# A change to a kernel

A Trainium2 kernel in raw Bass. Each change is traced through the code before it is run; then its result is given, and at the end why.

## The inputs

From the reference program:

~~~python
kernel_name = 'mk_vit_tower_d2_tok_img768_r4_a18938'
~~~

The reference program's inputs, by name, type and shape:

~~~text
x: float32 [64, 96, 96, 3]
L0_tok_gamma: float32 [3840]
L0_tok_beta: float32 [3840]
L0_tok_W: float32 [3840, 192]
L0_tok_b: float32 [192]
L0_attn_W_qkv: float32 [12, 16, 48]
L0_attn_b_qkv: float32 [12, 48]
L0_attn_W_out: float32 [192, 192]
L0_attn_b_out: float32 [192]
L0_ffn_qkv_w: float32 [192, 2304]
L0_ffn_qkv_b: float32 [2304]
L0_ffn_q_norm_w: float32 [64]
L0_ffn_q_norm_b: float32 [64]
L0_ffn_k_norm_w: float32 [64]
L0_ffn_k_norm_b: float32 [64]
L0_ffn_wg_w: float32 [192, 10]
L0_ffn_wg0_w: float32 [192, 2]
L0_ffn_wg1_w: float32 [192, 2]
L0_ffn_proj_w: float32 [768, 192]
L0_ffn_proj_b: float32 [192]
L1_attn_w_qkv: float32 [2304, 192]
L1_attn_w_out: float32 [192, 768]
L1_attn_b_out: float32 [192]
L1_attn_scale: float32 [12]
L1_ffn_w1: float32 [12, 192]
L1_ffn_w2: float32 [3072, 12]
L1_ffn_w_mfc: float32 [3072, 192]
L1_ffn_w_proj: float32 [192, 3072]
~~~

## The kernel

This version passes the check below. Parts that the changes do not touch are left out, as marked.

~~~python
from contextlib import ExitStack
import numpy as np
import concourse.bass as bass
from concourse import mybir
F32 = mybir.dt.float32
F32R = mybir.dt.float32r
BF16 = mybir.dt.bfloat16
U32 = mybir.dt.uint32
ALU = mybir.AluOpType
ACT = mybir.ActivationFunctionType
AX = mybir.AxisListType
IMAGES, SIDE, CHANNELS, PATCH = 64, 96, 3, 16
DIM, HEADS = 192, 12
PER_SIDE = SIDE // PATCH
TOKENS = PER_SIDE * PER_SIDE
GROUP_IMAGES = 3
GT = GROUP_IMAGES * TOKENS
# ... lines 18 to 21 left out
GROUPS = 22
# ... lines 23 to 26 left out
WSIZE = WIN * WROW
KT = WIN // 2
SHIFTS = 5
FEATS = PATCH * PATCH * CHANNELS * SHIFTS
LO = 64
HID = 3072
HT = HID // 128
TOPK = 768
GATES = 14
MASKED = -1.0e30
# ... lines 37 to 39 left out
def build_in(nc, ins, out, ctx):
    def sem(name):
        return ctx.enter_context(nc.semaphore(name))
    base = (nc.sbuf_base + 63) // 64 * 64
    top = nc.sbuf_usable_end // 64 * 64
    class Plan:
        def __init__(self, at):
            self.at = (at + 31) // 32 * 32
        def __call__(self, name, shape, dtype=F32):
            size = int(np.prod(shape[1:])) * (2 if dtype == BF16 else 4)
            t = nc.alloc_sbuf_tensor_at(name, shape, dtype, offset=self.at)
            self.at = (self.at + size + 31) // 32 * 32
            assert self.at <= top, (name, self.at, top)
            return t
    fixed = Plan(base)
    h = fixed("h", [GT, GROUPS_LAID, DIM])
    ident = fixed("ident", [128, 128])
    ones = fixed("ones", [128, 128])
# ... lines 58 to 60 left out
    other = fixed("other", [128, 4 * GT], BF16)
    head_scale = fixed("head_scale", [128, 12])
    qk_affine = fixed("qk_affine", [128, 4])
# ... lines 64 to 66 left out
    oD = fixed("oD", [128, 6, DIM])
    out_bias = fixed("out_bias", [GT, 2, DIM])
    region = fixed.at
    QC = 2304 + GATES
    QD = 2304
    weights_at = (top - (4 * 4 * (QC + QD) + 64 * 10)) // 64 * 64
# ... lines 73 to 78 stand in the diff
    bank = [ctx.enter_context(nc.psum_tensor(f"bank{i}", [128, 512], F32)) for i in range(8)]
# ... lines 80 to 86 stand in the diff
        eng.wait_ge(done, block_engines * (phases.index(name) + 1))
    pA = phase_tokenizer(nc, ctx, sem, Plan(region), bank, h, ident, ones, loaded, weights_at)
    prep = weight_prep(nc, sem, Plan(staging_at), loaded, splitC, splitD)
    common = dict(nc=nc, sem=sem, bank=bank, h=h, ident=ident, ones=ones, owner=owner, other=other)
# ... lines 91 to 98 stand in the diff
    @block.sync
    def _(sp):
        for dst, name in ((ident, "ident"), (owner_f, "owner"), (other_f, "other")):
# ... lines 102 to 104 left out
        for dst, name in ((oB[:, :, :], "oB"), (oC[:, :, :], "oC"), (oD[:, :, :], "oD"),
                          (out_bias[:, :, :], "out_bias"), (head_scale[:, :], "head_scale"),
                          (qk_affine[:, :], "qk_affine")):
            sp.dma_start(dst, ins[name]).then_inc(loaded["small"], 16)
        phase_end(sp, "A")
# ... lines 110 to 120 stand in the diff
        pe.wait_ge(loaded["const"], 48)
        pA.tensor(pe)
        phase_end(pe, "A")
        pe.wait_ge(loaded["wB"], 16)
        pe.wait_ge(loaded["small"], 96)
        pe.wait_ge(cast_done, 2)
        B.tensor(pe)
        phase_end(pe, "B")
        C.tensor(pe)
# ... lines 130 to 139 stand in the diff
        act.preload_act_table_set("natural_log_exp_and_others")
        pA.scalar(act)
        phase_end(act, "A")
        act.wait_ge(loaded["small"], 96)
        B.scalar(act, beside=prep.scalar)
        phase_end(act, "B")
        C.scalar(act)
# ... lines 147 to 156 stand in the diff
        dve.memset(ones[:, :], 1.0).then_inc(pA.ones_set, 1)
        dve.wait_ge(loaded["const"], 48)
        dve.tensor_copy(owner[:, :], owner_f[:, :]).then_inc(cast_done, 1)
        dve.tensor_copy(other[:, :], other_f[:, :]).then_inc(cast_done, 1)
# ... lines 161 to 163 left out
        B.vector(dve, beside=prep.vector)
        phase_end(dve, "B")
        C.vector(dve)
# ... lines 167 to 176 stand in the diff
        pA.gpsimd(pool)
        phase_end(pool, "A")
        prep.gpsimd(pool)
        phase_end(pool, "B")
        C.gpsimd(pool)
# ... lines 182 to 191 stand in the diff
        pass
    p = A()
# ... lines 194 to 196 left out
    count = plan("A_count", [GT, WSIZE])
# ... lines 198 to 218 left out
    def load(sp, ins):
        sp.dma_start(xraw[0][:, :], ins["x"][0]).then_inc(slot_load[0], 16)
        sp.dma_start(count[:, :], ins["count"]).then_inc(loaded["tokc"], 16)
        sp.dma_start(gb[:, :, :], ins["tok_gb"]).then_inc(loaded["tokw"], 16)
        sp.dma_start(tok_b[:, :], ins["tok_b"]).then_inc(loaded["tokw"], 16)
        for k in range(SHIFTS):
            sp.dma_start(w5[:, k], ins["tok_w"][:, k]).then_inc(loaded["tokw"], 16)
            if k == 1:
                sp.dma_start(xraw[1][:, :], ins["x"][1]).then_inc(slot_load[1], 16)
        for c in range(2, CHUNKS):
            sp.wait_ge(s_xn, PER_SIDE * (c - 1))
            sp.wait_ge(s_sq, PER_SIDE * (c - 1))
            sp.dma_start(xraw[c % 2][:, :], ins["x"][c]).then_inc(slot_load[c % 2], 16)
# ... lines 232 to 377 left out
    p.load, p.vector, p.scalar, p.gpsimd, p.tensor = load, vector, scalar, gpsimd, tensor
# ... lines 379 to 391 left out
    def load(sp, ins):
        sp.wait_ge(s_zero, 1)
        sp.dma_start(raw0[:, :], ins["wC"][0:128, :]).then_inc(loaded["rawC"], 16)
        sp.dma_start(raw1[0:LO, :], ins["wC"][128:192, :]).then_inc(loaded["rawC"], 16)
        sp.dma_start(raw1[LO:128, :], ins["wC"][128:192, :]).then_inc(loaded["rawC"], 16)
        sp.dma_start(rawb[64:65, :], ins["wC"][192:193, :]).then_inc(loaded["rawC"], 16)
        sp.dma_start(rawb[96:97, :], ins["wC"][192:193, :]).then_inc(loaded["rawC"], 16)
        sp.wait_ge(s_lo, 3)
        sp.dma_start(raw0[:, 0:QD], ins["wD"][0:128, :]).then_inc(loaded["rawD"], 16)
        sp.dma_start(raw1[0:LO, 0:QD], ins["wD"][128:192, :]).then_inc(loaded["rawD"], 16)
        sp.dma_start(raw1[LO:128, 0:QD], ins["wD"][128:192, :]).then_inc(loaded["rawD"], 16)
# ... lines 403 to 407 left out
        t, lo, hi = centred[n]
# ... lines 409 to 456 left out
    p.load, p.vector, p.scalar, p.gpsimd = load, vector, scalar, gpsimd
    return p
def nth(g, per, k):
    return g * per + k + 1
def after(eng, s, count):
    if count > 0:
        eng.wait_ge(s, count)
def attention_buffers(plan, limit, end):
# ... lines 465 to 467 left out
    two = range(2)
    b.stats = [plan(f"t_stats{s}", [GT, 6]) for s in two]
# ... lines 470 to 477 stand in the diff
    b.v = [plan(f"t_v{s}", [GT, 768 + GATES]) for s in range(4)]
    b.ss = [plan(f"t_ss{s}", [GT, 128]) for s in two]
    b.lg = [plan(f"t_lg{s}", [GT, 128]) for s in two]
# ... lines 481 to 485 left out
    b.oT = plan("t_oT", [128, 6, GT])
    b.nmax = plan("t_nmax", [GT, HEADS])
    b.rsum = plan("t_rsum", [GT, HEADS])
    b.rinv = plan("t_rinv", [GT, HEADS])
# ... lines 490 to 492 left out
    b.top = [plan(f"t_top{s}", [GT, 8]) for s in two]
    b.pick = [plan(f"t_pick{s}", [GT, 8]) for s in two]
    b.gone = [plan(f"t_gone{s}", [GT, 16]) for s in two]
    b.gs = [plan(f"t_gs{s}", [GT, 16]) for s in two]
    assert plan.at <= limit, (plan.at, limit)
# ... lines 498 to 512 stand in the diff
        self.rows = 32 if small else 64
        self.per_tile = 128 // self.rows
# ... lines 515 to 528 stand in the diff
        names = ("stats mv log rstd xf T Tev xh xl Q Qev sq ss norm qn S max exp rinv rg pn PV PVev "
                 "O h hb kev gate_d gate_a init").split()
        absent = {"B": "xh xl sq ss norm qn rg hb kev gate_d gate_a", "C": "kev", "D": "rg gate_d gate_a"}[kind].split()
        self.s = {n: sem(f"{kind}_{n}") for n in names if n not in absent}
        self.xf_ops = 1 if small else 2
        self.xh_ops = 2 if kind == "C" else 1
        self.x_tiles = 3 if small else 2
        self.inits = {"B": 7, "C": 13, "D": 1}[kind]
    def turned(self, what, g, n=0):
        return self.turns.index((what, g, n)) + 1 if g >= 0 else 0
    def by_vector(self, turn):
        return self.kind == "D" and turn[0] == "qk" and turn[2] >= 2
    def evacuated(self, eng, what, g, n=0, before=0):
        first = self.turned(what, g, n) - before
        if g >= 0 and first > 0:
            late = sum(self.by_vector(t) for t in self.turns[:first])
            after(eng, self.s["Tev"], first - late)
            if late:
                after(eng, self.s["kev"], late)
    def turn_bank(self, what, g, n=0):
        return self.tbank[self.turns.index((what, g, n)) % 2]
    def head_rows(self, hd):
        lo = self.rows * (hd % self.per_tile)
        return lo, lo + self.rows
    def vector(self, dve, beside=None):
        s, b, kind = self.s, self.b, self.kind
        def norm_stats(g):
            k = g % 2
            dve.bn_stats(b.stats[k][:, :], self.h[:, g, :]).then_inc(s["stats"], 1)
            after(dve, s["stats"], nth(g, 1, 0))
            dve.bn_aggr(b.mv[k][:, :], b.stats[k][:, :]).then_inc(s["mv"], 1)
        def norm_apply(g):
            k = g % 2
            x = self.h[:, g, :]
# ... lines 563 to 569 stand in the diff
            dve.tensor_scalar(b.xf[k][:, 0:DIM], x, b.mv[k][:, 0:1], b.rstd[k][:, 0:1],
                              ALU.subtract, ALU.mult).then_inc(s["xf"], 1)
            dve.tensor_scalar(b.xf[k][:, DIM:256], x[:, 128:DIM], b.mv[k][:, 0:1], b.rstd[k][:, 0:1],
                              ALU.subtract, ALU.mult).then_inc(s["xf"], 1)
# ... lines 574 to 577 left out
            dve.tensor_copy(b.xh[k][:, :, :], b.xt[g % 3][:, 0:2, :]).then_inc(s["xh"], 1)
            if kind == "C":
                dve.tensor_copy(b.xe[k][0:LO, :], b.xt[g % 3][0:LO, 1, :]).then_inc(s["xh"], 1)
# ... lines 581 to 623 left out
        def scale_k(g, u):
# ... lines 625 to 627 left out
            t0 = 3 * (u - 2)
            src = self.turn_bank("qk", g, u)[:, 0:3 * GT].rearrange("p (a n) -> p a n", a=3)
# ... lines 630 to 635 stand in the diff
                after(dve, s["hb"], nth(g, 1, 0))
            x = self.h[:, g, :]
            dve.tensor_tensor(x, self.pv[1][0:GT, 256:256 + DIM], x, ALU.add).then_inc(s["h"], 1)
# ... lines 639 to 697 left out
        if kind != "D":
            for k in range(2):
                dve.memset(b.qT[k][:, :, :], 0.0).then_inc(s["init"], 1)
        if kind == "B":
            for k in range(2):
# ... lines 703 to 709 stand in the diff
        if kind == "C":
            for k in range(2):
                dve.memset(b.xe[k][64:97, :].bitcast(F32), 0.0).then_inc(s["init"], 1)
                dve.memset(b.g10[k][:, :], -1.0).then_inc(s["init"], 1)
                dve.memset(b.pick[k][:, :], -1.0).then_inc(s["init"], 1)
            dve.wait_ge(s["init"], 8)
# ... lines 716 to 747 left out
        for g in range(GROUPS):
# ... lines 749 to 761 left out
            if g + 4 < GROUPS:
                norm_apply(g + 4)
            gate_step(4)
# ... lines 765 to 770 stand in the diff
            gate_step(7)
            if kind == "B" and more2:
                values_in(g + 2)
            row_max(g, 2)
            gate_step(8)
# ... lines 776 to 781 stand in the diff
            gate_step(10)
            weigh(g, 2)
            if kind == "D" and more:
                scale_k(g + 1, 3)
# ... lines 786 to 791 stand in the diff
            if kind != "B" and more2:
# ... lines 793 to 800 stand in the diff
            k = g % 2
            after(pool, s["Qev"], nth(g, self.q_per, 2 * m + 1))
            if self.kind == "C":
# ... lines 804 to 809 left out
        def split_lo(g):
# ... lines 811 to 814 left out
            pool.tensor_tensor(b.xl[k][:, :], b.xt[g % 3][:, 0, :], b.xh[k][:, 0, :].bitcast(F32), ALU.subtract)\
                .then_inc(s["xl"], 1)
            after(pool, s["xl"], nth(g, 2, 0))
            pool.tensor_tensor(b.xh[k][LO:128, 1, :], b.xt[g % 3][LO:128, 1, :], b.xh[k][LO:128, 1, :].bitcast(F32),
                               ALU.subtract).then_inc(s["xl"], 1)
# ... lines 820 to 825 stand in the diff
            if g != -2 and g + 3 < GROUPS:
                split_lo(g + 3)
            if g + 2 < GROUPS:
# ... lines 829 to 834 stand in the diff
            k = g % 2
            after(act, s["mv"], nth(g, 1, 0))
            act.activation(b.logv[k][:, :], b.mv[k][:, 1:2], ACT.Ln, bias=1e-5).then_inc(s["log"], 1)
# ... lines 838 to 851 stand in the diff
            src = self.qbank[c % 2]
            if c < 4:
                if c == 0:
                    after(act, s["T"], self.turned("qk", g - 2, self.qk_uses - 1))
                act.copy(b.raw[k][:, 384 * c:384 * c + 384], src[0:GT, 0:384]).then_inc(s["Qev"], 1)
# ... lines 857 to 881 left out
        def copy_qk(g, u):
# ... lines 883 to 887 left out
            if is_q:
                q = b.qT[g % 2][:, :, :].rearrange("p (t j) n -> p t j n", j=self.per_tile)
                for j in range(self.per_tile):
                    lo, hi = self.head_rows(j)
# ... lines 892 to 903 left out
        def exps(g, c):
# ... lines 905 to 907 left out
            for n in range(4):
                m = 4 * c + n
                act.activation(b.p[g % 2][:, m, :], self.sbank[(3 * g + c) % 2][0:GT, n * GT:(n + 1) * GT], ACT.Exp,
                               bias=b.nmax[:, m:m + 1], accum_out=b.rsum[:, m:m + 1]).then_inc(s["exp"], 1)
# ... lines 912 to 947 left out
            copy_qk(0, u)
# ... lines 949 to 956 stand in the diff
                copy_chunk(g + 2, 0)
# ... lines 958 to 997 left out
            if g + 6 < GROUPS:
# ... lines 999 to 1013 stand in the diff
            k = g % 2
            dst = self.qbank[(self.q_per * g + c) % 2]
            after(pe, s["Qev"], nth(g, self.q_per, c) - 2)
            if kind == "B":
                self.evacuated(pe, "x", g)
                for t in range(3):
                    mm = pe.matmul(dst[0:GT, 128 * t:128 * t + 128], b.xt[g % 3][:, t, :], self.w[:, t, 2, :],
# ... lines 1021 to 1027 left out
            cols = slice(384 * c, 384 * c + n)
            o = dst[0:GT, 0:n]
            hi, lo, hi2, lo2 = self.w
            last = b.xe[k][0:97, :] if kind == "C" else b.xh[k][:, 1, :]
# ... lines 1032 to 1036 left out
        def turn_qk(g, u):
            k = g % 2
            bank = self.turn_bank("qk", g, u)
# ... lines 1040 to 1044 left out
            for n in range(3):
                o = bank[:, n * GT:(n + 1) * GT]
                if kind == "B":
                    mm = pe.matmul(o, self.w[:, n, u, :], b.xt[g % 3][:, n, :], start=True, stop=True)
                else:
                    mm = pe.transpose(o, b.raw[k][:, 128 * (3 * u + n):128 * (3 * u + n + 1)], I[0:GT, 0:GT])
            mm.then_inc(s["T"], 1)
        def scores(g, c):
# ... lines 1053 to 1057 left out
            for n in range(4):
                hd = 4 * c + n
                mm = pe.matmul(o[0:GT, n * GT:(n + 1) * GT], b.qT[g % 2][:, hd, :], b.kT[g % 2][:, hd // self.per_tile, :],
                               start=False, stop=True, skip_group_check=True)
            mm.then_inc(s["S"], 1)
        def turn_p(g, c):
# ... lines 1064 to 1066 left out
            for n in range(4):
                mm = pe.transpose(t[0:GT, n * GT:(n + 1) * GT], b.p[g % 2][:, 4 * c + n, :], I[0:GT, 0:GT])
            mm.then_inc(s["T"], 1)
        def values(g, n):
# ... lines 1071 to 1077 left out
            for t in range(self.pv_split[n]):
                for j in range(self.per_tile):
                    hd = (4 * n + t) * self.per_tile + j
                    lo, hi = self.head_rows(hd)
                    mm = pe.matmul(self.pv[n][lo:hi, t * GT:(t + 1) * GT], b.v[g % 4][:, self.vd * hd:self.vd * (hd + 1)],
                                   b.pT[:, hd, :], start=True, stop=True)
            mm.then_inc(s["PV"], 1)
        def output(g):
# ... lines 1086 to 1088 left out
            for t in range(self.tiles):
                mm = pe.matmul(o, b.oT[:, t, :], self.wout[:, t, :], start=(t == 0), stop=(t == self.tiles - 1))
# ... lines 1091 to 1094 left out
        for n in range(2):
            for c in range(self.q_per):
                project(n, c)
            if n == 0:
                turn_x(2)
        for u in range(self.qk_uses):
            turn_qk(0, u)
# ... lines 1102 to 1108 stand in the diff
            if before:
                turn_p(g - 1, 0)
# ... lines 1111 to 1141 left out
                project(g + 2, 5)
            if before:
# ... lines 1144 to 1149 stand in the diff
    BITS = 30
    UNIT = 4
# ... lines 1152 to 1180 stand in the diff
        again = Plan_at(plan, at)
        self.hid = [again(f"f_hid{n}", [128, self.UNIT * GT]) for n in range(4)]
        self.hid_hi = [again(f"f_hid_hi{n}", [128, self.UNIT * GT], F32R) for n in range(4)]
# ... lines 1184 to 1194 stand in the diff
        sp.dma_start(self.w1[0:LO, 1, :], ins["w1"][128:192, :]).then_inc(self.loaded["ffn"], 16)
# ... lines 1196 to 1291 stand in the diff
        o = self.bank[6]
        pe.matmul(o[0:12, 0:IMAGES], self.w1[:, 0, :], self.pooled[:, 0, 0:IMAGES], start=True, stop=False)
        pe.matmul(o[0:12, 0:IMAGES], self.w1[0:LO, 1, :], self.pooled[0:LO, 1, 0:IMAGES], start=False, stop=True)\
          .then_inc(s["c1"], 1)
        pe.wait_ge(s["c1s"], 1)
        for c in range(self.half // 512):
            for a in range(2):
                at = self.half * a + 512 * c
                mm = pe.matmul(self.bank[c][64 * a:64 * a + 64, :], self.c1[:, 0:IMAGES], self.w2[:, at:at + 512],
# ... lines 1301 to 1315 left out
        for q in range(3):
            for n in range(4):
                t = 4 * q + n
                mm = pe.transpose(self.bank[q][:, n * 128:(n + 1) * 128], self.scan[:, 128 * t:128 * (t + 1)],
                                  self.ident[:, :])
            mm.then_inc(s["mT"], 1)
    def scalar_select(self, act):
        s, sm = self.s, self.small
        act.wait_ge(s["c1"], 1)
        act.activation(self.c1[:, 0:IMAGES], self.bank[6][0:12, 0:IMAGES], ACT.Relu, scale=1.0 / TOKENS)\
           .then_inc(s["c1s"], 1)
        act.wait_ge(s["nmax"], 1)
# ... lines 1328 to 1333 stand in the diff
        for q in range(3):
            act.wait_ge(s["mT"], q + 1)
            for a in range(2):
                src = self.bank[q][:, :].rearrange("p (t a n) -> p t a n", a=2, n=IMAGES)
# ... lines 1338 to 1343 stand in the diff
        pool.tensor_tensor(self.wd[:, :, 256:], self.raw_down[:, :, 0:128], self.wd[:, :, 0:128].bitcast(F32),
                           ALU.subtract).then_inc(s["dlo"], 1)
# ... lines 1346 to 1352 stand in the diff
            dve.wait_ge(s["ck"], c + 1)
            dve.tensor_reduce(sm[:, c:c + 1], self.bank[c][:, :], AX.X, ALU.max).then_inc(s["max"], 1)
        dve.wait_ge(s["max"], CK)
        dve.tensor_reduce(sm[:, 6:7], sm[:, 0:CK], AX.X, ALU.max).then_inc(s["max"], 1)
# ... lines 1357 to 1363 stand in the diff
        dve.reciprocal(sm[:, 15:16], total).then_inc(s["rinv"], 1)
        dve.wait_ge(s["rinv"], 1)
# ... lines 1366 to 1384 stand in the diff
        dve.wait_ge(s["eq"], 1)
        dve.tensor_scalar(self.eq[:, :], self.p[:, :], threshold, None, ALU.is_equal, ALU.add,
                          accum_out=sm[:, 18:19]).then_inc(s["eq"], 1)
        dve.wait_ge(s["eq"], 2)
# ... lines 1389 to 1391 left out
        dve.tensor_scalar(sm[:, 19:20], total, -1.0, float(TOPK), ALU.mult, ALU.add).then_inc(s["eq"], 1)
# ... lines 1393 to 1406 left out
    def tensor_mlp(self, pe):
# ... lines 1408 to 1411 left out
        def up(m):
            u, g0, n, t = order[m]
            w = self.columns(g0, n)
            cols, f = slice(g0 * GT, g0 * GT + w), slice(128 * t, 128 * (t + 1))
# ... lines 1416 to 1418 left out
            hi, lo, hi2, lo2 = self.wu
# ... lines 1420 to 1469 left out
            dve.tensor_copy(self.oT[1][:, 0:w], self.bank[5][:, 0:w]).then_inc(s["oT"], 1)
# ... lines 1471 to 1481 left out
        late = None
# ... lines 1483 to 1510 left out
        late = None
# ... lines 1512 to 1533 left out
        total = IMAGES * TOKENS
# ... lines 1535 to 1539 left out
def Plan_at(plan, at):
    return type(plan)(at)
# ... lines 1542 to 1547 left out
    A = {}
# ... lines 1549 to 1588 left out
    A["qk_affine"] = np.ascontiguousarray(np.stack([np.tile(np.asarray(v), 2) for v in (
        L0_ffn_q_norm_w, L0_ffn_q_norm_b, L0_ffn_k_norm_w, L0_ffn_k_norm_b)], 1))
# ... lines 1591 to 1602 left out
    A["bits"] = np.tile(np.array([1 << (FeedForward.BITS - 1 - n) for n in range(FeedForward.BITS)], np.uint32), (128, 1))
# ... lines 1604 to 1607 left out
    A["other"] = full_depth(np.tile(np.repeat((1 - np.eye(GROUP_IMAGES)) * MASKED, TOKENS, 1), (1, 4)).astype(f))
    return A
def kernel(**inputs):
# ... lines 1611 to 1614 left out
    ins = {name: nc.dram_tensor(f"in_{name}", a.shape, mybir.dt.from_np(a.dtype), kind="ExternalInput").ap()
# ... lines 1616 to 1620 left out
~~~

## The check

Each version is built for the chip and then run in the instruction-level simulator with its race detector on. The run must end, and the outputs must be finite and agree with the reference within bounds. A version can fail by a data race, a semaphore race, a deadlock, NaN or inf, wrong values, a read of memory that it has not written, or a refusal by the build. The simulator fills memory that was never written with NaN and refuses most reads of bytes that still belong to an earlier tile.

## Change 1, to the kernel above

~~~diff
--- before.py
+++ after.py
@@ -73,6 +73,7 @@
     wreg = Plan(weights_at)
     splitC = [wreg("wC_hi", [128, QC], F32R), wreg("wC_lo", [128, QC], F32R),
               wreg("wC_hi2", [128, QC], F32R), wreg("wC_lo2", [97, QC], F32R)]
+    wD_at = wreg.at
     splitD = [wreg("wD_hi", [128, QD], F32R), wreg("wD_lo", [128, QD], F32R),
               wreg("wD_hi2", [128, QD], F32R), wreg("wD_lo2", [128, QD], F32R)]
     staging_at = (weights_at - 12 * QC - 1024) // 64 * 64
@@ -80,7 +81,7 @@
     loaded = {n: sem("ld_" + n) for n in ("const", "wB", "small", "rawC", "rawD", "tokc", "tokw", "tokx0", "tokx1",
                                             "ffn", "rawU", "wdn")}
     done = sem("phases_done")
-    phases = ("A", "B", "C", "D", "E1", "E2")
+    phases = ("A", "B", "C", "D", "E")
     block_engines = 5
     def phase_end(eng, name):
         eng.drain().then_inc(done, 1)
@@ -91,8 +92,8 @@
     shared = attention_buffers(Plan(region), staging_at, weights_at)
     B = Attention("B", shared, weights=wB, wout=oB, bias=None, **common)
     C = Attention("C", shared, weights=splitC, wout=oC, bias=out_bias[:, 0, :], qk_affine=qk_affine, **common)
-    D = Attention("D", shared, weights=splitD, wout=oD, bias=out_bias[:, 1, :], head_scale=head_scale, **common)
-    F = FeedForward(nc, sem, Plan(region), bank, h, ident, ones, loaded, top)
+    F = FeedForward(nc, sem, Plan(region), Plan(shared.end), bank, h, ident, ones, loaded, wD_at)
+    D = Attention("D", shared, weights=splitD, wout=oD, bias=out_bias[:, 1, :], head_scale=head_scale, tail=F, **common)
     cast_done = sem("cast_done")
     stored = sem("stored")
     block = ctx.enter_context(nc.Block())
@@ -110,11 +111,10 @@
         prep.load(sp, ins)
         phase_end(sp, "B")
         phase_end(sp, "C")
+        F.load(sp, ins)
         phase_end(sp, "D")
-        F.load(sp, ins)
-        phase_end(sp, "E1")
-        F.load_down(sp, ins)
-        phase_end(sp, "E2")
+        F.load_weights(sp, ins)
+        phase_end(sp, "E")
         F.store(sp, out, stored)
     @block.tensor
     def _(pe):
@@ -130,10 +130,8 @@
         phase_end(pe, "C")
         D.tensor(pe)
         phase_end(pe, "D")
-        F.tensor_norm(pe)
-        phase_end(pe, "E1")
         F.tensor_select(pe)
-        phase_end(pe, "E2")
+        phase_end(pe, "E")
         F.tensor_mlp(pe)
     @block.scalar
     def _(act):
@@ -147,10 +145,8 @@
         phase_end(act, "C")
         D.scalar(act)
         phase_end(act, "D")
-        F.scalar_norm(act)
-        phase_end(act, "E1")
         F.scalar_select(act)
-        phase_end(act, "E2")
+        phase_end(act, "E")
         F.scalar_mlp(act)
     @block.vector
     def _(dve):
@@ -167,10 +163,8 @@
         phase_end(dve, "C")
         D.vector(dve)
         phase_end(dve, "D")
-        F.vector_norm(dve)
-        phase_end(dve, "E1")
         F.vector_select(dve)
-        phase_end(dve, "E2")
+        phase_end(dve, "E")
         F.vector_mlp(dve)
     @block.gpsimd
     def _(pool):
@@ -182,10 +176,8 @@
         phase_end(pool, "C")
         D.gpsimd(pool)
         phase_end(pool, "D")
-        F.gpsimd_norm(pool)
-        phase_end(pool, "E1")
         F.gpsimd_select(pool)
-        phase_end(pool, "E2")
+        phase_end(pool, "E")
         F.gpsimd_mlp(pool)
 def phase_tokenizer(nc, ctx, sem, plan, bank, h, ident, ones, loaded, weights_at):
     class A:
@@ -470,8 +462,8 @@
     b.mv = [plan(f"t_mv{s}", [GT, 2]) for s in two]
     b.logv = [plan(f"t_logv{s}", [GT, 1]) for s in two]
     b.rstd = [plan(f"t_rstd{s}", [GT, 1]) for s in two]
-    b.xf = [plan(f"t_xf{s}", [GT, 384]) for s in two]
-    b.xt = [plan(f"t_xt{s}", [128, 3, GT]) for s in range(3)]
+    b.xf = [plan(f"t_xf{s}", [GT, 512]) for s in two]
+    b.xt = [plan(f"t_xt{s}", [128, 4, GT]) for s in range(3)]
     b.xh = [plan(f"t_xh{s}", [128, 2, GT], F32R) for s in two]
     b.xl = [plan(f"t_xl{s}", [128, GT], F32R) for s in two]
     b.xe = [plan(f"t_xe{s}", [97, GT], F32R) for s in two]
@@ -498,15 +490,16 @@
     b.raw = [plan(f"t_raw{s}", [GT, 1536]) for s in two]
     b.sq = plan("t_sq", [GT, 1536])
     assert plan.at <= end, (plan.at, end)
+    b.end = plan.at
     return b
 class Attention:
     gate_parts = 13
     gate_ops = 19
     def __init__(self, kind, buf, weights, wout, bias, nc, sem, bank, h, ident, ones, owner, other,
-                 qk_affine=None, head_scale=None):
+                 qk_affine=None, head_scale=None, tail=None):
         self.kind, self.b, self.w, self.wout, self.bias = kind, buf, weights, wout, bias
         self.h, self.ident, self.ones, self.owner, self.other = h, ident, ones, owner, other
-        self.qk_affine, self.head_scale = qk_affine, head_scale
+        self.qk_affine, self.head_scale, self.tail = qk_affine, head_scale, tail
         self.qbank, self.sbank, self.tbank = bank[0:2], bank[2:4], bank[4:6]
         self.pv = bank[6:8]
         small = kind == "B"
@@ -515,14 +508,16 @@
         self.tiles = HEADS // self.per_tile
         self.qk_uses = 2 if small else 4
         self.qk_act = 4 if kind == "C" else 2
+        self.x_turns = GROUPS + 7 if tail else GROUPS
         self.turns = [("x", g, 0) for g in range(3)] + [("qk", 0, u) for u in range(self.qk_uses)]
         for g in range(GROUPS + 1):
             before, more = g > 0, g + 1 < GROUPS
-            self.turns += [("x", g + 3, 0)] if g + 3 < GROUPS else []
+            self.turns += [("x", g + 3, 0)] if g + 3 < self.x_turns else []
             self.turns += [("p", g - 1, 0), ("p", g - 1, 1)] if before else []
             self.turns += [("qk", g + 1, 0)] if more else []
             self.turns += [("p", g - 1, 2)] if before else []
             self.turns += [("qk", g + 1, u) for u in range(1, self.qk_uses)] if more else []
+        self.turns += [("x", n, 0) for n in range(GROUPS + 4, self.x_turns)]
         self.vd = 32 if small else 64
         self.q_per = 1 if small else 6
         self.pv_split = [3] if small else [4, 2]
@@ -563,7 +558,7 @@
             after(dve, s["rstd"], nth(g, 1, 0))
             self.evacuated(dve, "x", g - 2)
             if kind == "B":
-                dve.tensor_scalar(b.xf[k][:, :].rearrange("p (t c) -> p t c", c=128)[:, :, 0:64],
+                dve.tensor_scalar(b.xf[k][:, 0:384].rearrange("p (t c) -> p t c", c=128)[:, :, 0:64],
                                   x.rearrange("p (t c) -> p t c", c=64), b.mv[k][:, 0:1], b.rstd[k][:, 0:1],
                                   ALU.subtract, ALU.mult).then_inc(s["xf"], 1)
                 return
@@ -630,6 +625,29 @@
             dve.tensor_tensor(b.kT[g % 2][:, t0:t0 + 3, :], src,
                               self.head_scale[:, 6 + t0:9 + t0].unsqueeze(2).to_broadcast([128, 3, GT]),
                               ALU.mult).then_inc(s["kev"], 1)
+        def tail_stats(f):
+            if self.tail and 0 <= f < GROUPS:
+                t, k = self.tail, f % 2
+                after(dve, s["h"], nth(f, 1, 0))
+                dve.bn_stats(t.stats[k][:, :], self.h[:, f, :]).then_inc(t.s["stats"], 1)
+                after(dve, t.s["stats"], f + 1)
+                dve.bn_aggr(t.mv[k][:, :], t.stats[k][:, :]).then_inc(t.s["mv"], 1)
+        def tail_apply(f):
+            if self.tail and 0 <= f < GROUPS:
+                t, k, n = self.tail, f % 2, f + 7
+                after(dve, t.s["rstd"], f + 1)
+                after(dve, s["T"], self.turned("x", n - 2))
+                for to, c in ((slice(256, 448), slice(0, DIM)), (slice(448, 512), slice(128, DIM))):
+                    dve.tensor_scalar(b.xf[n % 2][:, to], self.h[:, f, c], t.mv[k][:, 0:1], t.rstd[k][:, 0:1],
+                                      ALU.subtract, ALU.mult).then_inc(t.s["xf"], 1)
+        def tail_split(f):
+            if self.tail and 0 <= f < GROUPS:
+                t, n = self.tail, f + 7
+                x = b.xt[n % 3][:, 2:4, :]
+                self.evacuated(dve, "x", n)
+                dve.tensor_copy(t.xh[:, :, t.cols(f)], x).then_inc(t.s["xh"], 1)
+                dve.tensor_reduce(t.pooled[:, :, 3 * f:3 * f + 3], x.rearrange("p a (m n) -> p a m n", n=TOKENS),
+                                  AX.X, ALU.add).then_inc(t.s["pool"], 1)
         def residual(g):
             after(dve, s["O"], nth(g, 1, 0))
             if kind != "B":
@@ -703,7 +721,7 @@
                 dve.memset(b.xf[k][:, :], 0.0).then_inc(s["init"], 1)
             dve.wait_ge(s["init"], 4)
             for k in range(2):
-                dve.memset(b.xf[k][:, :].rearrange("p (t c) -> p t c", c=128)[:, :, 64:65], 1.0)\
+                dve.memset(b.xf[k][:, 0:384].rearrange("p (t c) -> p t c", c=128)[:, :, 64:65], 1.0)\
                    .then_inc(s["init"], 1)
             dve.tensor_scalar(self.w[:, :, 0, :], self.w[:, :, 0, :], float(DIM) ** -0.5, None, ALU.mult)\
                .then_inc(s["init"], 1)
@@ -765,6 +783,7 @@
             row_max(g, 1)
             gate_step(5)
             weigh(g, 0)
+            tail_split(g - 4)
             gate_step(6)
             if kind != "B" and more:
                 normalise(g + 1, 1)
@@ -776,6 +795,7 @@
             weigh(g, 1)
             if kind == "D" and more:
                 scale_k(g + 1, 2)
+            tail_apply(g - 3)
             gate_step(9)
             if kind != "B" and more2:
                 squares_sum(g + 2, 0)
@@ -786,6 +806,7 @@
             gate_step(11)
             if g + 6 < GROUPS:
                 norm_stats(g + 6)
+            tail_stats(g - 2)
             gate_step(12)
             if kind != "B" and more2:
                 squares_sum(g + 2, 1)
@@ -793,8 +814,14 @@
                 normalise(g + 2, 0)
             if beside:
                 beside(dve, g)
-        residual(GROUPS - 2)
-        residual(GROUPS - 1)
+        tail_split(GROUPS - 4)
+        tail_apply(GROUPS - 3)
+        for g in (GROUPS - 2, GROUPS - 1):
+            residual(g)
+            tail_stats(g)
+            tail_apply(g)
+        for g in range(GROUPS - 3, GROUPS):
+            tail_split(g)
     def gpsimd(self, pool):
         s, b = self.s, self.b
         def squares(g, m):
@@ -820,6 +847,14 @@
         def add_bias(g):
             after(pool, s["xf"], nth(g, 2, 1))
             pool.tensor_tensor(self.h[:, g, :], self.h[:, g, :], self.bias, ALU.add).then_inc(s["hb"], 1)
+        def tail_lo(f):
+            if self.tail and 0 <= f < GROUPS:
+                t, x, c = self.tail, b.xt[(f + 7) % 3], self.tail.cols(f)
+                after(pool, t.s["xh"], f + 1)
+                pool.tensor_tensor(t.xl[:, c], x[:, 2, :], t.xh[:, 0, c].bitcast(F32), ALU.subtract)\
+                    .then_inc(t.s["xl"], 1)
+                pool.tensor_tensor(t.xh[LO:128, 1, c], x[LO:128, 3, :], t.xh[LO:128, 1, c].bitcast(F32),
+                                   ALU.subtract).then_inc(t.s["xl"], 1)
         split_lo(0)
         split_lo(1)
         for g in range(-2, GROUPS):
@@ -829,6 +864,9 @@
                 squares(g + 2, 0)
                 squares(g + 2, 1)
                 add_bias(g + 2)
+            tail_lo(g - 4)
+        for f in range(GROUPS - 4, GROUPS):
+            tail_lo(f)
     def scalar(self, act, beside=None):
         s, b, kind = self.s, self.b, self.kind
         def norm_root(g):
@@ -838,14 +876,28 @@
             after(act, s["log"], nth(g, 1, 0))
             act.activation(b.rstd[k][:, :], b.logv[k][:, :], ACT.Exp, scale=-0.5).then_inc(s["rstd"], 1)
         def copy_x(g):
-            k = g % 2
             after(act, s["T"], self.turned("x", g))
             t = self.turn_bank("x", g)
-            if kind != "B":
+            lo, hi = 0, self.x_tiles
+            if g >= GROUPS:
+                lo = hi
+            elif kind != "B":
                 after(act, s["xl"], nth(g - 3, 2, 1))
                 after(act, s["xh"], nth(g - 3, self.xh_ops, self.xh_ops - 1))
-            w = self.x_tiles
-            act.copy(b.xt[g % 3][:, 0:w, :], t[:, 0:w * GT].rearrange("p (a n) -> p a n", a=w)).then_inc(s["Tev"], 1)
+            if self.tail and g >= 7:
+                hi = 4
+                after(act, self.tail.s["xl"], 2 * (g - 9))
+                after(act, self.tail.s["xh"], g - 9)
+                after(act, self.tail.s["pool"], g - 9)
+            act.copy(b.xt[g % 3][:, lo:hi, :], t[:, lo * GT:hi * GT].rearrange("p (a n) -> p a n", a=hi - lo))\
+               .then_inc(s["Tev"], 1)
+        def tail_root(f):
+            if self.tail and 0 <= f < GROUPS:
+                t, k = self.tail, f % 2
+                after(act, t.s["mv"], f + 1)
+                act.activation(t.logv[k][:, :], t.mv[k][:, 1:2], ACT.Ln, bias=1e-5).then_inc(t.s["log"], 1)
+                after(act, t.s["log"], f + 1)
+                act.activation(t.rstd[k][:, :], t.logv[k][:, :], ACT.Exp, scale=-0.5).then_inc(t.s["rstd"], 1)
         def copy_chunk(g, c):
             k = g % 2
             after(act, s["Q"], nth(g, self.q_per, c))
@@ -949,8 +1001,9 @@
         for g in range(GROUPS + 1):
             this, before, more = g < GROUPS, g > 0, g + 1 < GROUPS
             chunks = kind != "B" and g + 2 < GROUPS
-            if g + 3 < GROUPS:
+            if g + 3 < self.x_turns:
                 copy_x(g + 3)
+            tail_root(g - 3)
             if kind == "C" and more:
                 gate_exp(g + 1)
             if chunks:
@@ -999,15 +1052,28 @@
                 norm_root(g + 6)
             if beside:
                 beside(act, g)
+        if self.tail:
+            tail_root(GROUPS - 2)
+            copy_x(GROUPS + 4)
+            copy_x(GROUPS + 5)
+            tail_root(GROUPS - 1)
+            copy_x(GROUPS + 6)
     def tensor(self, pe):
         s, b, kind = self.s, self.b, self.kind
         I = self.ident
         def turn_x(g):
             k = g % 2
             t = self.turn_bank("x", g)
-            after(pe, s["xf"], nth(g, self.xf_ops, self.xf_ops - 1))
+            lo, hi = 0, self.x_tiles
+            if g >= GROUPS:
+                lo = hi
+            else:
+                after(pe, s["xf"], nth(g, self.xf_ops, self.xf_ops - 1))
+            if self.tail and g >= 7:
+                hi = 4
+                after(pe, self.tail.s["xf"], 2 * (g - 6))
             self.evacuated(pe, "x", g, before=2)
-            for n in range(self.x_tiles):
+            for n in range(lo, hi):
                 mm = pe.transpose(t[:, n * GT:(n + 1) * GT], b.xf[k][:, 128 * n:128 * (n + 1)], I[0:GT, 0:GT])
             mm.then_inc(s["T"], 1)
         def project(g, c):
@@ -1102,7 +1168,7 @@
         for g in range(GROUPS + 1):
             this, before, more, more2 = g < GROUPS, g > 0, g + 1 < GROUPS, g + 2 < GROUPS
             chunks = kind != "B" and more2
-            if g + 3 < GROUPS:
+            if g + 3 < self.x_turns:
                 turn_x(g + 3)
             if more2:
                 project(g + 2, 0)
@@ -1144,6 +1210,8 @@
                 output(g - 1)
             if kind != "B" and more:
                 turn_qk(g + 1, 3)
+        for n in range(GROUPS + 4, self.x_turns):
+            turn_x(n)
 class FeedForward:
     NT = GROUPS * GT
     NI = GROUPS * GROUP_IMAGES
@@ -1152,29 +1220,31 @@
     LAG = 3
     UNITS = [4, 4, 4, 4, 3, 3]
     OUT = 2 * DIM
-    def __init__(self, nc, sem, plan, bank, h, ident, ones, loaded, top):
+    def __init__(self, nc, sem, plan, late, bank, h, ident, ones, loaded, above):
         self.h, self.ident, self.bank, self.loaded = h, ident, bank, loaded
         two = range(2)
-        self.stats = [plan(f"f_stats{s}", [GT, 6]) for s in two]
-        self.mv = [plan(f"f_mv{s}", [GT, 2]) for s in two]
-        self.logv = [plan(f"f_logv{s}", [GT, 1]) for s in two]
-        self.rstd = [plan(f"f_rstd{s}", [GT, 1]) for s in two]
-        self.xf = [plan(f"f_xf{s}", [GT, 256]) for s in two]
-        self.xt = [plan(f"f_xt{s}", [128, 2, GT]) for s in two]
-        self.xh = plan("f_xh", [128, 2, self.NT], F32R)
-        self.xl = plan("f_xl", [128, self.NT], F32R)
-        self.pooled = plan("f_pooled", [128, 2, self.NI])
+        self.xh = late("f_xh", [128, 2, self.NT], F32R)
+        self.xl = late("f_xl", [128, self.NT], F32R)
+        self.pooled = late("f_pooled", [128, 2, self.NI])
+        self.stats = [late(f"f_stats{s}", [GT, 6]) for s in two]
+        self.mv = [late(f"f_mv{s}", [GT, 2]) for s in two]
+        self.logv = [late(f"f_logv{s}", [GT, 1]) for s in two]
+        self.rstd = [late(f"f_rstd{s}", [GT, 1]) for s in two]
+        self.w1 = late("f_w1", [128, 2, 12])
+        self.c1 = late("f_c1", [12, self.NI])
+        self.half = HID // 2
+        self.small = late("f_small", [128, 24])
+        self.word = late("f_word", [128, 4], U32)
+        self.bits = late("f_bits", [128, self.BITS], U32)
+        self.halves = late("f_halves", [128, 3, 128])
+        self.w2 = Plan_at(late, late.at)("f_w2", [12, HID])
+        assert late.at + 4 * HID <= above, (late.at, above)
+        self.wd = late("f_wd", [128, HT, self.OUT], F32R)
+        self.maskT = late("f_maskT", [128, HT, self.NI])
+        self.p = late("f_p", [128, self.half])
+        self.eq = late("f_eq", [128, self.half], BF16)
+        self.scan = late("f_scan", [128, self.half])
         self.wu = [plan(f"f_wu{n}", [128, HID], F32R) for n in range(4)]
-        self.w2 = Plan_at(plan, plan.at)("f_w2", [12, HID])
-        self.wd = plan("f_wd", [128, HT, self.OUT], F32R)
-        self.maskT = plan("f_maskT", [128, HT, self.NI])
-        self.w1 = plan("f_w1", [128, 2, 12])
-        self.c1 = plan("f_c1", [12, self.NI])
-        self.half = HID // 2
-        self.small = plan("f_small", [128, 24])
-        self.word = plan("f_word", [128, 4], U32)
-        self.bits = plan("f_bits", [128, self.BITS], U32)
-        self.halves = plan("f_halves", [128, 3, 128])
         at = plan.at
         self.raw = [plan(f"f_raw{n}", [128, HID]) for n in two]
         self.raw_down = Plan_at(plan, at)("f_raw_down", [128, HT, DIM])
@@ -1184,11 +1254,8 @@
         self.hid_lo = [again(f"f_hid_lo{n}", [128, self.UNIT * GT], F32R) for n in range(4)]
         assert again.at <= plan.at
         self.oT = [plan(f"f_oT{n}", [128, self.UNIT * GT]) for n in two]
-        self.p = plan("f_p", [128, self.half])
-        self.eq = plan("f_eq", [128, self.half], BF16)
-        self.scan = plan("f_scan", [128, self.half])
-        names = ("stats mv log rstd xf T Tev xh xl pool c1 c1s ck max nmax exp rsum rinv p init cand count step "
-                 "prefix eq mask other sum total need padding mT mTev up hid hi lo dn dhi dlo h whi wlo oT back").split()
+        names = ("stats mv log rstd xf xh xl pool c1 c1s ck max nmax exp rsum rinv p cand count step "
+                 "base eq mask other sum total need padding mT mTev up hid hi lo dn dhi dlo h whi wlo oT back").split()
         self.s = {n: sem("F_" + n) for n in names}
     def load(self, sp, ins):
         sp.dma_start(self.w1[:, 0, :], ins["w1"][0:128, :]).then_inc(self.loaded["ffn"], 16)
@@ -1196,96 +1263,14 @@
         sp.dma_start(self.w2[:, :], ins["w2"]).then_inc(self.loaded["ffn"], 16)
         sp.dma_start(self.halves[:, :, :], ins["halves"]).then_inc(self.loaded["ffn"], 16)
         sp.dma_start(self.bits[:, :], ins["bits"]).then_inc(self.loaded["ffn"], 16)
+    def load_weights(self, sp, ins):
         sp.dma_start(self.raw[0][:, :], ins["w_mfc"][0:128, :]).then_inc(self.loaded["rawU"], 16)
         sp.dma_start(self.raw[1][0:LO, :], ins["w_mfc"][128:192, :]).then_inc(self.loaded["rawU"], 16)
         sp.dma_start(self.raw[1][LO:128, :], ins["w_mfc"][128:192, :]).then_inc(self.loaded["rawU"], 16)
-    def load_down(self, sp, ins):
+        sp.wait_ge(self.s["wlo"], 2)
         sp.dma_start(self.raw_down[:, :, :], ins["w_proj"]).then_inc(self.loaded["wdn"], 16)
     def cols(self, g):
         return slice(g * GT, (g + 1) * GT)
-    def vector_norm(self, dve):
-        s = self.s
-        def stats(g):
-            k = g % 2
-            dve.bn_stats(self.stats[k][:, :], self.h[:, g, :]).then_inc(s["stats"], 1)
-            dve.wait_ge(s["stats"], g + 1)
-            dve.bn_aggr(self.mv[k][:, :], self.stats[k][:, :]).then_inc(s["mv"], 1)
-        def apply(g):
-            k = g % 2
-            dve.wait_ge(s["rstd"], g + 1)
-            if g >= 2:
-                dve.wait_ge(s["T"], g - 1)
-            for n, c in enumerate((slice(0, DIM), slice(128, DIM))):
-                dve.tensor_scalar(self.xf[k][:, 0:DIM] if n == 0 else self.xf[k][:, DIM:256], self.h[:, g, c],
-                                  self.mv[k][:, 0:1], self.rstd[k][:, 0:1], ALU.subtract, ALU.mult)\
-                   .then_inc(s["xf"], 1)
-        def split(g):
-            k = g % 2
-            dve.wait_ge(s["Tev"], g + 1)
-            dve.tensor_copy(self.xh[:, :, self.cols(g)], self.xt[k][:, :, :]).then_inc(s["xh"], 1)
-            dve.tensor_reduce(self.pooled[:, :, 3 * g:3 * g + 3],
-                              self.xt[k][:, :, :].rearrange("p a (m n) -> p a m n", n=TOKENS), AX.X, ALU.add)\
-               .then_inc(s["pool"], 1)
-        stats(0)
-        stats(1)
-        apply(0)
-        for g in range(GROUPS):
-            if g + 2 < GROUPS:
-                stats(g + 2)
-            if g + 1 < GROUPS:
-                apply(g + 1)
-            split(g)
-    def scalar_norm(self, act):
-        s = self.s
-        for g in range(GROUPS + 1):
-            if g < GROUPS:
-                k = g % 2
-                act.wait_ge(s["mv"], g + 1)
-                act.activation(self.logv[k][:, :], self.mv[k][:, 1:2], ACT.Ln, bias=1e-5).then_inc(s["log"], 1)
-                act.wait_ge(s["log"], g + 1)
-                act.activation(self.rstd[k][:, :], self.logv[k][:, :], ACT.Exp, scale=-0.5).then_inc(s["rstd"], 1)
-            if g:
-                m = g - 1
-                act.wait_ge(s["T"], m + 1)
-                if m >= 2:
-                    act.wait_ge(s["pool"], m - 1)
-                    act.wait_ge(s["xl"], 2 * (m - 1))
-                act.copy(self.xt[m % 2][:, :, :], self.bank[m % 2][:, 0:2 * GT].rearrange("p (a n) -> p a n", a=2))\
-                   .then_inc(s["Tev"], 1)
-        act.wait_ge(self.loaded["rawU"], 48)
-        act.copy(self.wu[0][:, :], self.raw[0][:, :]).then_inc(s["whi"], 1)
-        act.copy(self.wu[2][:, :], self.raw[1][:, :]).then_inc(s["whi"], 1)
-    def gpsimd_norm(self, pool):
-        s = self.s
-        for g in range(GROUPS):
-            k, c = g % 2, self.cols(g)
-            pool.wait_ge(s["xh"], g + 1)
-            if g:
-                pool.wait_ge(s["xl"], 2 * g)
-            pool.tensor_tensor(self.xl[:, c], self.xt[k][:, 0, :], self.xh[:, 0, c].bitcast(F32), ALU.subtract)\
-                .then_inc(s["xl"], 1)
-            pool.wait_ge(s["xl"], 2 * g + 1)
-            pool.tensor_tensor(self.xh[LO:128, 1, c], self.xt[k][LO:128, 1, :], self.xh[LO:128, 1, c].bitcast(F32),
-                               ALU.subtract).then_inc(s["xl"], 1)
-        pool.wait_ge(s["xl"], 2 * GROUPS)
-        pool.wait_ge(s["whi"], 1)
-        pool.tensor_tensor(self.wu[1][:, :], self.raw[0][:, :], self.wu[0][:, :].bitcast(F32), ALU.subtract)\
-            .then_inc(s["wlo"], 1)
-        pool.wait_ge(s["whi"], 2)
-        pool.wait_ge(s["wlo"], 1)
-        pool.tensor_tensor(self.wu[3][:, :], self.raw[1][:, :], self.wu[2][:, :].bitcast(F32), ALU.subtract)\
-            .then_inc(s["wlo"], 1)
-    def tensor_norm(self, pe):
-        s = self.s
-        for g in range(GROUPS):
-            k = g % 2
-            pe.wait_ge(s["xf"], 2 * (g + 1))
-            if g >= 2:
-                pe.wait_ge(s["Tev"], g - 1)
-            for a in range(2):
-                mm = pe.transpose(self.bank[k][:, a * GT:(a + 1) * GT], self.xf[k][:, 128 * a:128 * (a + 1)],
-                                  self.ident[0:GT, 0:GT])
-            mm.then_inc(s["T"], 1)
     def tensor_select(self, pe):
         s, sm = self.s, self.small
         pe.wait_ge(self.loaded["ffn"], 80)
@@ -1328,6 +1313,10 @@
         for c in range(self.half // 512):
             act.activation(self.p[:, 512 * c:512 * c + 512], self.bank[c][:, :], ACT.Exp, bias=sm[:, 7:8],
                            accum_out=sm[:, 8 + c:9 + c]).then_inc(s["exp"], 1)
+        act.wait_ge(self.loaded["rawU"], 48)
+        act.copy(self.wu[0][:, :], self.raw[0][:, :]).then_inc(s["whi"], 1)
+        act.copy(self.wu[2][:, :], self.raw[1][:, :]).then_inc(s["whi"], 1)
+        act.wait_ge(s["ck"], self.half // 512)
         act.wait_ge(self.loaded["wdn"], 16)
         act.copy(self.wd[:, :, 0:DIM], self.raw_down[:, :, :]).then_inc(s["dhi"], 1)
         into = self.maskT[:, :, :].rearrange("p (a t) n -> p t a n", a=2)
@@ -1338,6 +1327,12 @@
                 act.copy(into[:, 4 * q:4 * q + 4, a, 0:IMAGES], src[:, :, a, :]).then_inc(s["mTev"], 1)
     def gpsimd_select(self, pool):
         s = self.s
+        pool.wait_ge(s["whi"], 1)
+        pool.tensor_tensor(self.wu[1][:, :], self.raw[0][:, :], self.wu[0][:, :].bitcast(F32), ALU.subtract)\
+            .then_inc(s["wlo"], 1)
+        pool.wait_ge(s["whi"], 2)
+        pool.tensor_tensor(self.wu[3][:, :], self.raw[1][:, :], self.wu[2][:, :].bitcast(F32), ALU.subtract)\
+            .then_inc(s["wlo"], 1)
         pool.wait_ge(s["dhi"], 1)
         pool.tensor_tensor(self.wd[:, :, DIM:256], self.raw_down[:, :, 128:DIM], self.wd[:, :, 128:DIM].bitcast(F32),
                            ALU.subtract).then_inc(s["dlo"], 1)
@@ -1346,7 +1341,7 @@
     def vector_select(self, dve):
         s, sm, w = self.s, self.small, self.word
         CK = self.half // 512
-        prefix, cand, step = (w[:, n:n + 1] for n in range(3))
+        prefix, cand, step, base = (w[:, n:n + 1] for n in range(4))
         total = self.bank[7][:, 0:1]
         dve.memset(self.maskT[:, :, IMAGES:], 0.0).then_inc(s["padding"], 1)
         for c in range(CK):
@@ -1357,7 +1352,6 @@
         dve.wait_ge(s["max"], CK + 1)
         dve.wait_ge(s["other"], 1)
         dve.tensor_scalar(sm[:, 7:8], total, sm[:, 6:7], -1.0, ALU.max, ALU.mult).then_inc(s["nmax"], 1)
-        dve.memset(prefix, 0).then_inc(s["init"], 1)
         dve.wait_ge(s["exp"], CK)
         dve.tensor_reduce(sm[:, 14:15], sm[:, 8:8 + CK], AX.X, ALU.add).then_inc(s["rsum"], 1)
         dve.wait_ge(s["sum"], 1)
@@ -1366,19 +1360,22 @@
         dve.tensor_scalar(self.p[:, :], self.p[:, :], sm[:, 15:16], None, ALU.mult).then_inc(s["p"], 1)
         dve.tensor_copy(cand, self.bits[:, 0:1]).then_inc(s["cand"], 1)
         dve.wait_ge(s["p"], 1)
-        dve.wait_ge(s["init"], 1)
         for n in range(self.BITS):
             dve.wait_ge(s["cand"], n + 1)
             dve.tensor_scalar(self.eq[:, :], self.p[:, :], cand.bitcast(F32), None, ALU.is_ge, ALU.add,
                               accum_out=sm[:, 16:17]).then_inc(s["count"], 1)
+            last = n + 1 == self.BITS
+            if not last:
+                dve.tensor_tensor(base, cand, self.bits[:, n + 1:n + 2], ALU.bitwise_xor).then_inc(s["base"], 1)
             dve.wait_ge(s["total"], n + 1)
             dve.scalar_tensor_tensor(out=step, in0=total, scalar=float(TOPK), in1=self.bits[:, n:n + 1],
-                                     op0=ALU.is_ge, op1=ALU.mult).then_inc(s["step"], 1)
+                                     op0=ALU.is_lt, op1=ALU.mult).then_inc(s["step"], 1)
             dve.wait_ge(s["step"], n + 1)
-            dve.tensor_tensor(prefix, prefix, step, ALU.bitwise_or).then_inc(s["prefix"], 1)
-            dve.wait_ge(s["prefix"], n + 1)
-            if n + 1 < self.BITS:
-                dve.tensor_tensor(cand, prefix, self.bits[:, n + 1:n + 2], ALU.bitwise_or).then_inc(s["cand"], 1)
+            if not last:
+                dve.wait_ge(s["base"], n + 1)
+            dve.tensor_tensor(prefix if last else cand, cand if last else base, step, ALU.bitwise_xor)\
+               .then_inc(s["cand"], 1)
+        dve.wait_ge(s["cand"], self.BITS + 1)
         threshold = prefix.bitcast(F32)
         dve.tensor_scalar(self.eq[:, :], self.p[:, :], threshold, None, ALU.is_gt, ALU.add,
                           accum_out=sm[:, 17:18]).then_inc(s["eq"], 1)
~~~

### Trace

1. Hunks in order.
- `wD_at`: start of `splitD`. Phases shrink to A, B, C, D, E.
- `F` is built before `D` with two plans (`region`, `shared.end`); `D` gets `tail=F`.
- SP: `F.load` after C, `F.load_weights` after D, store after E. The `*_norm` calls go on four engines.
- `xf` widens to 512 columns, `xt` to 4 tiles; `b.end` is recorded.
- `x_turns` = 29 for D; `turns` gains ("x", 22..28). B's views keep `0:384`.
- DVE `tail_stats/apply/split`, Pool `tail_lo`, ACT `tail_root`, widened `copy_x` and `turn_x`: semaphores `F_stats mv log rstd xf xh xl pool`, banks 4/5.
- FeedForward layout: `late` plan; `w2` aliases `wd`.
- `load_weights`: `rawU` loads, `wait_ge(wlo, 2)`, `raw_down` load.
- `wu` copies move to `scalar_select` and `gpsimd_select`; added `act.wait_ge(s["ck"], 3)`.
- Bit search rewritten with `base`, `is_lt`, xor.

2. Layout. `xh` takes 2×2376×4 = 19008 B and `xl` 9504 B, from `shared.end`; small tensors add about 2.6 KiB; `w2` adds 12288 B, about 43.4 KB together. The gap up to `wD_at` includes `splitC`, 4×2318×4 = 37088 B, plus `weights_at` − `shared.end`, which cannot be formed from the printed lines. These bytes overlap `splitC`, dead after `phase_end` C, and `F.load` is issued after it. `wd` onward overlaps `splitD` and is first written after `phase_end` D. `wu` 49152 + `raw` 24576 + `oT` 3456 = 77184 B from `region`; no assert compares this with `shared.end`, and that offset is left out. PSUM: 4×108 = 432 ≤ 512 columns.

3. Shift: tail group f rides on turn n = f+7. `tail_apply(f)` writes `xf[n%2][256:512]` after T ≥ turned("x", n−2), the last PE read of that slot. `turn_x(n)` waits `F_xf ≥ 2(n−6)` = 2(f+1): n=7 gives 2, n=28 gives 44, equal to 22×2. DVE issues `tail_apply(g−3)` in trip g; PE needs it at `turn_x(g+4)` in trip g+1. The waited turn x(g+2) is issued in trip g−1. No cycle arises.

4. `copy_x(n)` overwrites `xt[n%3][2:4]`, last read by tail group n−10. Waits: `xl ≥ 2(n−9)`, `xh ≥ n−9`, `pool ≥ n−9`. For n=10: 2, 1, 1, group 0 done. For n=28: 38, 19, 19, group 18 done. `tail_split(f)` runs in DVE trip f+4 after `evacuated("x", f+7)`, from ACT trip f+4. That helper also waits on `kev` for turns before x(g+3): `scale_k(g,·)` was issued in DVE trip g−1, so it is met.

5. Statistics slots. `tail_stats(f)` waits `h ≥ f+1` in trip f+2; the closing `residual(20)`, `residual(21)` of the old code put `residual(g−2)` in trip g, which fits. `bn_aggr(f)` rewrites `mv[k]`, read by ACT's Ln of f−2; `tail_apply(f−2)` waited `rstd ≥ f−1`, after that Ln. `tail_root(f)` rewrites `rstd[k]` after `mv ≥ f+1`, which follows `tail_apply(f−2)` in the VectorE FIFO, the arrangement the removed code had.

6. Epilogue. DVE: split(18), apply(19), residual(20), stats, apply(20), residual(21), stats, apply(21), split(19..21). split(18) needs `copy_x(25)`, first in ACT trip 22, needing apply(18) from DVE trip 21. apply(20) waits on x25 and `tail_root(20)`, right after ACT's loop. apply(21) waits on x26, which needs only apply(19) and `output(21)` before it on PE, and `tail_root(21)` behind `copy_x(26)`, `copy_x(27)`. Those need groups 16 and 17 consumed, done in trips 20 and 21. `copy_x(28)` needs split(18). The chain is acyclic. Whether `output(21)` waits on `residual(20)` is left out; `residual(20)` sits only behind split(18) and apply(19), whose `tail_root(19)` is early in ACT trip 22.

7. `tail_lo` drops the Pool self-waits. The first op writes `xl[:, c]`, the second `xh[LO:128, 1, c]`, and neither reads the other's output; columns differ per group. The cross-core hazard in the Trainium skill, GPSIMD Engine Reference, concerns reading what the preceding instruction wrote, which does not occur.

8. Bit search. With cand = prefix|bit_n, base = cand^bit_{n+1}; step = bit_n if total < 768; the new cand = base^step. This equals the old recurrence. Last trip: prefix = cand^step, `cand` count reaches 31 = BITS+1. The write of `cand` follows `step ≥ n+1`, hence `total`, hence the count op that read it. `base` n+1 is written after `cand ≥ n+2`.

9. `w2` against `wd`: `act.copy(self.wd[:, :, 0:DIM]...)` follows `ck ≥ 3`, the last `w2` matmul. Pool's `wd` writes follow `dhi`. `maskT` starts 36864 B past `w2`'s start, beyond its 12288 B.

10. `raw_down` against `raw`. `Plan_at(plan, at)` puts `raw_down` (24×192×4 = 18432 B) at `raw[0]`, covering `raw[0]` (12288 B) and 6144 B of `raw[1]`. Formerly `phase_end` E1 separated them; now `sp.wait_ge(wlo, 2)` does. Pool's two ops read `raw[0]`, `raw[1]` after `whi ≥ 1`, `≥ 2`, so ACT's reads are covered too. Is the dropped `pool.wait_ge(s["wlo"], 1)` needed? The value 2 needs both increments, each posted on completion, so both reads have ended. No cycle: ACT exps, `rawU`, copies, Pool, SP, `wdn`, ACT; the mask transposes are evacuated afterwards and DVE's search waits on none of these but the exps.

11. PSUM in select: ACT's exps read banks 0..2 after `nmax`, behind all DVE max reductions; unchanged. `c1` and `small` moved only.

12. End of kernel. `loaded["ffn"]` reaches 80 and PE waits on it; DVE reads `bits` behind PE results. `dve.tensor_copy(cand, self.bits[:, 0:1])` follows `sum`, a PE product after that wait. `phase_end` D: SP drains with `F.load` possibly in flight; destinations lie in `late` below `wD_at`, distinct from the tail tensors.

13. Overlap in phase D of `xf`: `norm_apply(g+4)` writes columns 0:256 and `tail_apply(g−3)` 256:512 of slot (g+4)%2, disjoint. `copy_x` for n ≥ 22 writes tiles 2:4 only and reads only columns 216:432 of the bank, which `turn_x` wrote. For n in 3..6 only 0:2. The bank alternation for added turns is covered by `evacuated(..., before=2)`; `turn_x(26)` waits for the evacuation two turns back, p(21,1), done in ACT trip 22 (x25, p0, p1, p2, x26). B's memset covers all 512 columns legally.

14. Weighing. No printed line leaves a race, cycle or unwritten read open. Open items rest on omitted lines: the `above` assert, and whether `oT` ends below `shared.end`. `oT` is written in the MLP phase while `xh` is read there, so an overlap would matter; the attention buffers include `v` 4×3128, `raw` 12288, `sq` 6144, `xt` 5184, `xf` 4096, `qT`, `p`, and cannot be totalled. The riskiest new access is the `raw_down` DMA over `raw`, closed by `sp.wait_ge(self.s["wlo"], 2)`. The forecast is a pass.

Verdict before the run: it passes the check (chance of passing: 62 in 100).

### Result

The version failed with a data race.

~~~text
RaceCondition: Serialization hazard (Pool instruction with Q7 core 4 reading SBUF partitions 64-79 then Pool instruction with Q7 core 0 reading SBUF partitions 64-79): the earlier instruction is Pool instruction #184 and engine Pool is only synchronized with Pool instructions through #180 when the current instruction issues; two Q7 cores both reading, or both writing, the same 16 SBUF partitions at the same time can corrupt data and hang the Pool engine (seen on trn2 hardware). Make the Pool engine wait for the earlier instruction's completion before it issues the current one.
Earlier instruction:
I-21155 :  PL TensorTensor wait:S[F_xh]>=1 out=[dt.float32r@f_xl_152_set:[[2376, 128], [1, 108]]] in=[dt.float32@t_xt1_105_set+216:[[432, 128], [1, 108]], dt.float32@f_xh_151_set:[[4752, 128], [1, 108]]] op=AluOpType.subtract  update:S[F_xl]++1
Current instruction:
I-21156 :  PL TensorTensor out=[dt.float32r@f_xh_151_set+306504:[[4752, 64], [1, 108]]] in=[dt.float32@t_xt1_105_set+27972:[[432, 64], [1, 108]], dt.float32@f_xh_151_set+306504:[[4752, 64], [1, 108]]] op=AluOpType.subtract  update:S[F_xl]++1
~~~

## Trying a fix

The message names two reads of partitions 64-79. #184 is `tail_lo(0)`'s first subtraction, over 128 partitions from 0, where core 4 serves 64-79. The current instruction is the second, from `LO` = 64; cores count from the operand's start, so core 0 serves 64-79. Synchronization reaches only #180. Step 7 considers only data dependences, but two cores on the same partitions need none. The removed `gpsimd_norm` waited `xl` at `2 * g + 1` between the operations and at `2 * g` before the next group; `tail_lo` dropped both. A repair needs a completion wait inside the pair and one after it, because `split_lo`, `squares` or the next `tail_lo` follows from partition 0. Both belong in `tail_lo`, covering every caller. The `wu` subtractions both start at 0 and need no such wait.

~~~diff
--- before.py
+++ after.py
@@ -854,6 +854,8 @@
                 pool.tensor_tensor(t.xl[:, c], x[:, 2, :], t.xh[:, 0, c].bitcast(F32), ALU.subtract)\
                     .then_inc(t.s["xl"], 1)
+                after(pool, t.s["xl"], 2 * f + 1)
                 pool.tensor_tensor(t.xh[LO:128, 1, c], x[LO:128, 3, :], t.xh[LO:128, 1, c].bitcast(F32),
                                    ALU.subtract).then_inc(t.s["xl"], 1)
+                after(pool, t.s["xl"], 2 * f + 2)
         split_lo(0)
         split_lo(1)
~~~

Group f brings `F_xl` to `2 * f + 1` and then `2 * f + 2`, so each wait counts only Pool instructions already issued and cannot close a cycle. The first separates the named reads; the second protects whatever Pool runs next, including the closing loop. No space is added. The remaining risk is a second fault behind this one: the unasserted end of `oT` against `shared.end`, or a wait in left-out lines. A pass is likely. Chance of passing: 82 in 100.

The patched version passed the check.

The run confirms that the two waits together clear the reported hazard and that no second fault shows; the patched version was not run on a chip. The patch cures the fault by ordering real completions, and gives up Pool's overlap inside and after each pair. The closing wait was not tested alone, and behind the last group it precedes only a drain. That `squares` starts at partition 0 rests on left-out lines.

## Why change 1 failed

The deciding rule comes from the message: two Q7 cores must not both read, or both write, the same 16 partitions at the same time. The bytes may be disjoint; the shared partitions are enough. The Trainium skill, GPSIMD Engine Reference, agrees that consecutive Pool instructions are no barrier between cores. The message reports corruption and hangs seen on trn2; no chip run is shown. Before the change, the self-waits of `gpsimd_norm` protected this pair.

The trace in hindsight. Step 7 stood on the fault and closed it: the hazard "concerns reading what the preceding instruction wrote, which does not occur." It compared bytes only, did not ask whether both instructions map cores to partitions alike, and took the one hazard a page names as the only one.

The printed code argued otherwise. `split_lo` keeps `after(pool, s["xl"], nth(g, 2, 0))` between the same two subtractions, as the removed code kept a wait there. Neither pair has a data dependence, so those waits likely served another purpose; what distinguishes the pair is that one call spans all partitions and the other `LO:128`. The step noted the dropped waits and asked only whether they ordered data.

Step 14's "No printed line leaves a race" is therefore false, and it ranked the `raw_down` DMA as riskiest, a line that the patched version leaves untouched. Step 2's small tensors total 2976 B with padding, not 2.6 KiB, giving 43776 B; nothing depends on it. The trace named no fault at all.

To carry over. Where a Pool compute instruction may still be running when a later one issues, compare the start partitions of their operands, from which the cores are counted, and not only their bytes. If different cores would both read, or both write, the same 16 partitions, the later instruction must be ordered after the earlier one's completion, by a wait of its own, by an explicit drain or by a chain of waits that implies it, even when their data are disjoint. An instruction on `LO:128` beside one on all 128 partitions is such a pair.
